# A change to a kernel

A Trainium2 kernel in raw Bass. Each change is traced through the code before it is run; then its result is given, and at the end why.

## The inputs

From the reference program:

~~~python
kernel_name = 'mk_hybrid_d2_jaxref_r8_c460b9'
~~~

The reference program's inputs, by name, type and shape:

~~~text
L0_attn_a_x: float32 [1, 2048, 256]
L0_attn_a_Wq: float32 [256, 256]
L0_attn_a_Wk: float32 [256, 256]
L0_attn_a_Wv: float32 [256, 256]
L0_attn_a_Wo: float32 [256, 256]
L0_attn_b_Wq: float32 [256, 256]
L0_attn_b_Wk: float32 [256, 256]
L0_attn_b_Wv: float32 [256, 256]
L0_attn_b_Wo: float32 [256, 256]
L0_ffn_w_gate: float32 [1024, 256]
L0_ffn_w_up: float32 [1024, 256]
L0_ffn_w_down: float32 [256, 1024]
L1_attn_a_W_attn: float32 [256, 768]
L1_attn_a_W_proj: float32 [256, 256]
L1_attn_a_lambda_q1: float32 [256]
L1_attn_a_lambda_k1: float32 [256]
L1_attn_a_lambda_q2: float32 [256]
L1_attn_a_lambda_k2: float32 [256]
L1_attn_b_Wkv: float32 [256, 64]
L1_attn_b_Wkup: float32 [64, 256]
L1_attn_b_Wvup: float32 [64, 256]
L1_attn_b_Wq: float32 [256, 256]
L1_attn_b_Wqr: float32 [256, 64]
L1_attn_b_Wkr: float32 [64, 64]
L1_attn_b_Wo: float32 [256, 256]
L1_ffn_weight: float32 [256, 256]
L1_ffn_scale: float32 [256]
~~~

## The kernel

This version passes the check below. Parts that the changes do not touch are left out, as marked.

~~~python
from contextlib import ExitStack
import numpy as np
import concourse.bass as bass
from concourse import mybir
F32 = mybir.dt.float32
F32R = mybir.dt.float32r
BF16 = mybir.dt.bfloat16
I32 = mybir.dt.int32
ALU = mybir.AluOpType
ACT = mybir.ActivationFunctionType
AX = mybir.AxisListType
P = 128
T, D, HID = 2048, 256, 1024
H, DH = 16, 16
NB = T // P
CH = 512
NC = T // CH
BPC = CH // P
KD = D // P
HG = 4
NG = H // HG
PARTS = 2
PRODUCTS = ((0, 0), (0, 1), (1, 0))
PAIRS = HG // 2
HALF = P // 2
SROWS = len(PRODUCTS) * DH
MROW = SROWS
KROWS = SROWS + PARTS
ROPE = 64
LATENT = 64
LN_EPS = 1e-5
EPS = 1e-7
LOWEST = -3.0e38
LAMBDA_INIT = 0.2
DIFF_SCALE = (D // H // 2) ** -0.5
MAX_NORM = 0.99
LAG = 2
SETS = 3
RING2 = 3
SLOTS = 2
QRING = 4
VW = DH + 1
CELL = "mspmsp"
CELL_FIRST = "msmspp"
HALVES = CELL.count("p")
LEAD = 3
MTR_AFTER, SUF_DUE, OTR_DUE = 1.4, 0.25, 3.5
class Count:
    def __init__(self, base=0):
        self.base, self.k = base, 0
    def next(self):
        self.k += 1
        return self.base + self.k
class Layer:
    def __init__(self, name, causal, zeros, rope, sem):
        self.name, self.causal, self.zeros, self.rope = name, causal, zeros, rope
        self.cells = [(c, g) for c in range(NC) for g in range(NG)]
        self.units, self.first, self.last = [], [], []
# ... lines 59 to 88 left out
        self.slot_free = s("slot_free")
# ... lines 90 to 98 left out
    def diagonal(self, u):
        n, sb, off = self.units[u]
        return self.causal and sb >= BPC * self.cells[n][0]
    def rope_tile(self, tb, i):
        return (tb % BPC) * (tb // BPC + 1) + i
# ... lines 104 to 146 left out
        self.ring = {}
# ... lines 148 to 150 left out
def build(nc, a, out):
    nc.disable_value_cache = True
    ctx = ExitStack()
    with ctx:
        def sb(name, shape, dt=F32):
            return ctx.enter_context(nc.sbuf_tensor(name, shape, dt))
        def with_rounded(name, shape):
            at = nc.sbuf_base
            return sb(name, shape), nc.alloc_sbuf_tensor_at(name + "R", shape, F32R, offset=at)
        def sem(name):
            return ctx.enter_context(nc.semaphore(name))
        X = sb("X", [P, NB, D])
        HT, HTR = with_rounded("HT", [P, NC, KD, CH])
        ON = HT[:].rearrange("p c k t -> p (c k t)").rearrange("p (b d) -> p b d", d=D)
        VX = sb("VX", [P, NB * H * VW + DH])
        VV = VX[:, 0:NB * H * VW].rearrange("p (b h d) -> p b h d", h=H, d=VW)
        KF, KS = with_rounded("KF", [P, NG * PAIRS * T])
        QF = KF[:, 2 * PAIRS * T:NG * PAIRS * T]
        QR, QS = with_rounded("QR", [P, (QRING - 1) * PAIRS * CH])
        Q_AT = [QS[:, i * PAIRS * CH:(i + 1) * PAIRS * CH] for i in range(QRING - 1)] + [HTR[:, NC - 1].rearrange("p k t -> p (k t)")]
        PF = sb("PF", [P, SETS * HG * CH])
        PT = PF[:].rearrange("p (u j t) -> p u j t", u=SETS, j=HG)
        WA, RSF = with_rounded("WA", [P, 6144])
        WB = sb("WB", [P, 4096])
        WC, WCR = with_rounded("WC", [P, 2816])
        MASK = sb("MASK", [P, CH], BF16)
        JUNK = sb("JUNK", [P, CH], BF16)
        OS = sb("OS", [P, CH])
        IDF = sb("IDF", [P, P])
        ONE = sb("ONE", [P, P])
        LATER = sb("LATER", [P, P])
        MP = sb("MP", [P, NC, HG, BPC])
        MX = sb("MX", [P, 2, HG, BPC])
        NM = sb("NM", [P, HG, PARTS, BPC])
        EM = sb("EM", [P, 2, HG, BPC])
        MR = sb("MR", [P, P])
        RZ = sb("RZ", [P, BPC, HG])
        ST = sb("ST", [P, BPC, 6])
        MV = sb("MV", [P, BPC, 2])
        NW = sb("NW", [P, 8, BPC])
        LAM = sb("LAM", [P, 8])
        QSC = sb("QSC", [P, 1])
        SEL = sb("SEL", [P, 2])
        PS = ctx.enter_context(nc.psum_tensor("PS", [P, 8 * CH], F32))
        bank = lambda b, n=CH, o=0: PS[:, b * CH + o:b * CH + o + n]
        GT = QF[:, 0:4096].rearrange("p (m t) -> p m t", t=CH)
        LNH = QF[:, 4096:6144].rearrange("p (x b d) -> p x b d", x=2, d=D)
        OT = QF[:, 6144:8192].rearrange("p (x k t) -> p x k t", x=2, k=KD)
        TH = PF[:, 0:1024].rearrange("p (x t) -> p x t", x=2)
        TA = PF[:, 1024:2048].rearrange("p (x t) -> p x t", x=2)
        Y2 = PF[:, 2048:3072].rearrange("p (b d) -> p b d", d=D)
        CUM = PF[:, 2048:4096].rearrange("p (x k t) -> p x k t", x=2, k=KD)
        CKV = PF[0:LATENT, 3072:4096].rearrange("p (x t) -> p x t", x=2)
        VH = PF[:, 4096:5120].rearrange("p (k t) -> p k t", k=KD)
        VS = PF[:, 5120:6144].rearrange("p (x t) -> p x t", x=2)
        STG = PF[:, 4096:6144].rearrange("p (x i t) -> p x i t", x=2, i=PARTS)
        COS = QF[0:ROPE, 0:T]
        SIN = QF[0:ROPE, T:2 * T]
        RA = PF[0:ROPE, 1024:2048].rearrange("p (x t) -> p x t", x=2)
        WGT = WA[:, 0:2048].rearrange("p (k m) -> p k m", k=KD)
        WUT = WA[:, 2048:4096].rearrange("p (k m) -> p k m", k=KD)
        WDT = WA[:, 4096:6144].rearrange("p (m d) -> p m d", d=D)
        sq = lambda w, o: w[:, o:o + KD * D].rearrange("p (k n) -> p k n", k=KD)
        W0 = {x: sq(WB, 512 * i) for i, x in enumerate(("q", "k", "v", "o"))}
        WL = {x: sq(WB, 2048 + 512 * i) for i, x in enumerate(("q", "k", "v", "o"))}
        WAT = WB[:, 0:1536].rearrange("p (k n) -> p k n", k=KD)
        W1A = {"q": sq(WB, 1536), "k": sq(WB, 2048), "v": WAT[:, :, 2 * D:3 * D], "o": sq(WB, 2560)}
        HV = H * VW
        FE = WC[:, 0:NC * HV].rearrange("p (c f) -> p c f", f=HV)
        FB = WC[:, NC * HV:(NC + BPC - 1) * HV].rearrange("p (b f) -> p b f", f=HV)
        SUF = WC[:, 7 * HV:8 * HV].rearrange("p (b j d) -> p b j d", b=BPC, j=HG)
        RES = WC[:, 8 * HV:9 * HV].rearrange("p (b j d) -> p b j d", b=BPC, j=HG)
        W2 = {"q": sq(WC, 0), "o": sq(WC, 512)}
        WN = sq(WC, 1024)
        SCALE = WC[:, 1536:1792]
        WKV = WC[:, 1792:1920].rearrange("p (k n) -> p k n", k=KD)
        WQR = [WC[:, 1920 + 128 * i:2048 + 128 * i].rearrange("p (k n) -> p k n", k=KD) for i in range(2)]
        WKR = [WC[0:LATENT, 2176 + 64 * i:2240 + 64 * i] for i in range(2)]
        WKUP = WC[0:LATENT, 2304:2560]
        WVUP = WC[0:LATENT, 2560:2816]
        RS = RSF[:].rearrange("p (i t) -> p i t", t=T)
        XT = X[:].rearrange("p b d -> p (b d)")
        AR = [w[:, n * CH:(n + 1) * CH] for w in (WB, XT) for n in range(8)]
        ROPE_Q, ROPE_K = (0, 0), (1, 2)
        RQ2 = WCR[:, 1792:2816].rearrange("p (x t) -> p x t", x=2)
        NAT = {"gate": QF[:, 0:2048].rearrange("p (m d) -> p m d", d=D),
               "up": QF[:, 2048:4096].rearrange("p (m d) -> p m d", d=D),
               "down": QF[:, 6144:8192].rearrange("p (r m) -> p r m", r=KD)}
        NATL = {x: PF[:, 2048 + 512 * i:2048 + 512 * (i + 1)].rearrange("p (e d) -> p e d", e=KD) for i, x in enumerate(("q", "k", "v", "o"))}
        LV = PF[:, 1024:2048].rearrange("p (i d) -> p i d", d=D)
        SQ = PF[:, 0:1024].rearrange("p (i d) -> p i d", d=D)
        L0 = Layer("a", True, True, False, sem)
        L1 = Layer("b", False, False, False, sem)
        L2 = Layer("c", True, False, True, sem)
        scr = {(L.name, w): nc.dram_tensor(f"parts_{L.name}_{w}", (PARTS, D, T), F32, kind="Internal").ap()
               for L in (L0, L1, L2) for w in "qk"}
        scr_x = nc.dram_tensor("residual", (P, NB, D), F32, kind="Internal").ap()
        scr_r = {w: nc.dram_tensor(f"rope_parts_{w}", (PARTS, ROPE, T), F32, kind="Internal").ap() for w in "qk"}
# ... lines 249 to 253 left out
        w2_in = sem("w2_in")
# ... lines 255 to 258 left out
        d_ready, d_free = sem("d_ready"), sem("d_free")
        a_ready, a_free = sem("a_ready"), sem("a_free")
# ... lines 261 to 263 left out
        ones_in = [sem(f"ones_in{i}") for i in range(4)]
# ... lines 265 to 271 left out
        vc = sem("vc")
        x_done = sem("x_done")
        x_out, x_back = sem("x_out"), sem("x_back")
        mask_low = sem("mask_low")
        att = {"A": L0, "B": L1, "C": L2}
        def each(*kinds):
            return [(k, c) for k in kinds for c in range(NC)]
        def wave(*kinds):
            return [(kinds[i], c) for t in range(2 * len(kinds) + NC) for i in range(len(kinds)) for c in [t - 2 * i] if 0 <= c < NC]
        start = wave("in", "p0")
        start.insert(start.index(("p0", 0)) + 1, ("wt", 0))
        PROGRAM = [("in", start), ("A", None), ("", wave("o0", "ffn", "lin", "ffn") + each("p1")), ("B", None),
                   ("", wave("o1", "hyp", "p2")), ("C", None), ("", wave("o2", "hypout"))]
        HAS_NORM = {"in", "o0", "ffn", "lin", "o1", "hyp", "o2"}
        OUTW = {"o0": W0["o"], "o1": W1A["o"], "o2": W2["o"], "lin": WL["o"]}
        PROJ = {"p0": (L0, W0, T ** -0.5), "p1": (L1, W1A, None), "p2": (L2, W2, (DH + ROPE) ** -0.5)}
        N_TRANSPOSED = 16
        BANKS = {"in": (0, 0), "wt": (0, N_TRANSPOSED), "p0": (4, 2), "p1": (4, 2), "p2": (8, 3), "o0": (2, 2), "o1": (2, 2), "o2": (2, 2),
                 "ffn": (18, 0), "lin": (6, 2), "hyp": (2, 0), "hypout": (2, 0)}
        D_COUNT, A_COUNT, HT_AT = {}, {}, []
        NORM_OF = {}
        d_total, a_total = 0, 0
        for kind, steps in PROGRAM:
            if steps is None:
                D_COUNT[kind], A_COUNT[kind] = d_total, a_total
                continue
            pending = False
            for i, (k, c) in enumerate(steps):
                steps[i] = (k, c, d_total, a_total)
                d_banks, a_banks = BANKS[k]
                d_total += d_banks
                a_total += a_banks
                if k == "wt":
                    wt_done = a_total
                if pending:
                    a_total += KD
                    HT_AT.append(a_total)
                pending = k in HAS_NORM
                if pending:
                    NORM_OF[k, c] = len(HT_AT)
        L_KEY = {"a": "A", "b": "B", "c": "C"}
        block = ctx.enter_context(nc.Block())
        K_DMAS = 16 * 12
        Q_DMAS = 16 * 6
        ROW_DMAS = 16 * HG
        ROPE_DMAS = 16 * 6
        PARTS_ORDER = [("q", 0), ("q", 1), ("k", 0), ("k", 1)]
        N_CONST = 6
        passed = {n: sem(f"passed_{n}") for n in ("sp", "pool", "dve")}
        def settled(name, engine):
            engine.sem_inc(passed[name], 1)
        @block.sync
        def _(sp):
# ... lines 325 to 340 left out
            def parts_to_dram(dst, rows, ready, count):
                n = parts.next() - 1
                sp.wait_ge(ready, count)
                sp.dma_start(dst, STG[0:rows, n % 2, :, :]).then_inc(parts_out[n % 2], 16)
            def one_rows(half, done):
                for h in range(2):
                    dst = KS[HALF * h + MROW:HALF * h + KROWS, half * 2 * PAIRS * T:(half + 1) * 2 * PAIRS * T].bitcast(F32)
                    src = ONE[0:PARTS, :].unsqueeze(1).to_broadcast([PARTS, 2 * PAIRS * NB, P])
                    sp.dma_start(dst.rearrange("i (n t) -> i n t", t=P), src).then_inc(done, 16)
            def project(kind, c, d0):
                L = PROJ[kind][0]
# ... lines 352 to 372 left out
            def head_rows(L, w, i, h, g, t):
                x = scr[L.name, w][i, g * HG * DH:(g + 1) * HG * DH, t]
                return x.rearrange("(r h d) t -> h d r t", h=2, d=DH)[h]
            def load_k(L, half, c, pieces=range(6)):
                t = slice(c * CH, (c + 1) * CH)
                for n in pieces:
                    product, h = n // 2, n % 2
                    row = HALF * h + product * DH
                    for g in (2 * half, 2 * half + 1):
                        x = KS[row:row + DH, g * PAIRS * T:(g + 1) * PAIRS * T].bitcast(F32)
                        sp.dma_start(x.rearrange("d (r t) -> d r t", r=PAIRS)[:, :, t], head_rows(L, "k", PRODUCTS[product][1], h, g, t))\
                            .then_inc(L.k_in[half][c], 16)
            def load_q(L, n):
                c, g = L.cells[n]
                t = slice(c * CH, (c + 1) * CH)
                for product in range(len(PRODUCTS)):
                    for h in range(2):
                        row = HALF * h + product * DH
                        x = Q_AT[L.q_slot[n][0]][row:row + DH].bitcast(F32)
                        sp.dma_start(x.rearrange("d (r t) -> d r t", r=PAIRS), head_rows(L, "q", PRODUCTS[product][0], h, g, t))\
                            .then_inc(L.q_in[L.q_slot[n][0]], 16)
            def parts_in_dram(L, c):
                for i in range(2):
                    sp.wait_ge(parts_out[i], 16 * ((parts_at[L.name, c] + 1 - i) // 2))
            def max_rows(L, n):
                sp.wait_ge(L.slot_free, L.ring["mtr", n])
                settled("sp", sp)
                k = PARTS * BPC
                for j in range(HG):
                    row = HALF * (j % 2) + MROW
                    dst = Q_AT[L.q_slot[n][0]][row:row + PARTS, j // 2 * CH:(j // 2 + 1) * CH].bitcast(F32)
                    sp.dma_start(dst.rearrange("i (n t) -> i n t", t=P), MR[j * k:(j + 1) * k, :]).then_inc(L.max_rows_in, 16)
            def load_rope(L, c, pieces=range(3)):
                if c > 0 and pieces[0] == 0:
                    sp.wait_ge(L.rope_in, c * ROPE_DMAS)
                rq, rk, t = scr_r["q"], scr_r["k"], slice(c * CH, (c + 1) * CH)
                for i in pieces:
                    top, bottom = ((rq[0], rq[1]), (rk[0], rk[0]), (rk[1], rk[1]))[i]
                    sp.dma_start(RS[0:ROPE, i, t].bitcast(F32), top[:, t]).then_inc(L.rope_in, 16)
                    sp.dma_start(RS[ROPE:P, i, t].bitcast(F32), bottom[:, t]).then_inc(L.rope_in, 16)
            def load_rope_q(L, c):
                t = slice(c * CH, (c + 1) * CH)
                sp.dma_start(RQ2[ROPE:P, c % 2, :].bitcast(F32), scr_r["q"][0][:, t]).then_inc(L.rope_q_in[c % 2], 16)
            def attention(L):
                parts_in_dram(L, NC - 1)
                load_k(L, 0, NC - 1)
                if L.rope:
                    load_rope(L, NC - 1)
                    for c in range(2):
                        load_rope_q(L, c)
                one_rows(1, ones_in[1 + "abc".index(L.name)])
                sp.wait_ge(a_free, A_COUNT[L_KEY[L.name]])
                load_q(L, QRING - 1)
                load_k(L, 1, 0)
                if not L.causal:
                    for c in range(1, NC):
                        load_k(L, 1, c)
                for n in range(len(L.cells)):
                    max_rows(L, n)
                    if L.causal and n in (0, 2, 4):
                        load_k(L, 1, n // 2 + 1)
                    for m in range(len(L.cells)):
                        if n > 0 and L.q_after[m] == n - 1:
                            sp.wait_ge(L.score_ready, HG * (L.last[n - 1] + 1))
                            settled("sp", sp)
                            load_q(L, m)
                    if L.rope and n in (NG, 2 * NG):
                        sp.wait_ge(L.score_ready, HG * (L.last[n - 1] + 1))
                        load_rope_q(L, n // NG + 1)
                if L.rope:
                    sp.wait_ge(L.slot_free, L.ring["max", len(L.jobs) - 1])
                    for c in range(NC):
                        b = slice(BPC * c, BPC * (c + 1))
                        sp.dma_start(X[:, b, :], scr_x[:, b, :]).then_inc(x_back, 16)
            sp.wait_ge(const_ready, N_CONST)
            one_rows(0, ones_in[0])
            for kind, steps in PROGRAM:
                if steps is None:
                    attention(att[kind])
                    if kind == "A":
                        sp.wait_ge(L0.slot_free, len(L0.ring))
                        for dst, src in ((W2["q"], km(a["L1b_q"])), (W2["o"], km(a["L1b_o"])), (WN, km(a["hyp_w"])),
                                         (SCALE, a["hyp_scale"].partition_broadcast(P)),
                                         (WKV, km(a["kv"])), (WKUP, a["kup"]), (WVUP, a["vup"])):
                            sp.dma_start(dst, src).then_inc(w2_in, 16)
                        half = ROPE // 2
                        for i in range(2):
                            for h in range(2):
                                o = half * (h if i == 0 else 1 - h)
                                dst = slice(o, o + half)
                                src = slice(half * h, half * (h + 1))
                                sp.dma_start(WQR[i][:, :, dst], km(a["qr"])[:, :, src]).then_inc(w2_in, 16)
                                sp.dma_start(WKR[i][:, dst], a["kr"][:, src]).then_inc(w2_in, 16)
                    continue
                for k, c, d0, a0 in steps:
                    if (k, c) == ("p1", 0):
                        sp.wait_ge(l1w_free, 1)
                        sp.dma_start(WAT, km(a["attn"])).then_inc(w1_in, 16)
                        sp.dma_start(W1A["o"], km(a["proj"])).then_inc(w1_in, 16)
                    if (k, c) == ("p2", 0):
                        sp.wait_ge(L1.pv_done, L1.n_unit)
                        sp.dma_start(COS, a["cos"]).then_inc(rope_tab_in, 16)
                        sp.dma_start(SIN, a["sin"]).then_inc(rope_tab_in, 16)
                    if k in PROJ:
                        project(k, c, d0)
                    if k == "p2":
                        sp.wait_ge(norm_ready, NORM_OF["hyp", c] + 1)
                        b = slice(BPC * c, BPC * (c + 1))
                        sp.dma_start(scr_x[:, b, :], X[:, b, :]).then_inc(x_out, 16)
# ... lines 482 to 490 left out
            def link(ins):
                ins.then_inc(gp, 1)
                pool.wait_ge(gp, order.next())
            consts = Count()
            def constant(ins):
                ins.then_inc(const_ready, 1)
                pool.wait_ge(const_ready, consts.next())
# ... lines 498 to 512 left out
                def add(dst, x, y):
                    g_.tensor_tensor(dst, x, y, ALU.add).then_inc(L0.suffix_ready, 1)
                    pool.wait_ge(L0.suffix_ready, chain.next())
# ... lines 516 to 527 left out
            def attention(L):
                chain = Count()
                for u, (n, sb_, off) in enumerate(L.units):
                    if L.zeros and u == L.first[n] and n % NG == 0:
                        later_sums(n // NG, chain)
                    if L.diagonal(u):
                        for j in range(HG):
                            tile = PT[:, u % SETS, j, off:off + P]
                            pool.wait_ge(L.exp_done, HG * u + j + 1)
                            g_.affine_select(out=tile, in_=tile, compare_op=ALU.is_ge, fill=0.0, base=0,
                                             pattern=[[1, P]], channel_multiplier=-1).then_inc(L.mask_done, 1)
# ... lines 539 to 558 left out
        def _(pe):
            mm = nc.tensor.matmul
            nd, na = Count(), Count()
            def d_bank():
                n = nd.next() - 1
                if n >= 4:
                    pe.wait_ge(d_free, n - 3)
                return n % 4
            def a_bank():
                n = na.next() - 1
                if n >= 4:
                    pe.wait_ge(a_free, n - 3)
                return 4 + n % 4
            def over_k(dst, left, right, n=KD):
                for k in range(n):
                    ins = mm(dst, left(k), right(k), start=k == 0, stop=k == n - 1)
                return ins
            def rope_product(dst, left, l0, m, right, r0, n, start=True):
                for r in range(PARTS):
                    ins = mm(dst, RS[:, left[r], l0:l0 + m], RS[:, right[r], r0:r0 + n], start=start and r == 0, stop=r == PARTS - 1)
                return ins
            def weight_transposes():
                pe.wait_ge(w_nat_in, 16 * 7)
                for w in ("gate", "up"):
                    for k in range(KD):
                        for m0 in range(0, HID // P, 4):
                            b = a_bank()
                            for i in range(4):
                                ins = nc.tensor.transpose(bank(b, P, i * P), NAT[w][:, m0 + i, k * P:(k + 1) * P], IDF[:])
                            ins.then_inc(a_ready, 1)
                for m in range(0, HID // P, 2):
                    b = a_bank()
                    for i in range(4):
                        ins = nc.tensor.transpose(bank(b, P, i * P), NAT["down"][:, i % 2, (m + i // 2) * P:(m + i // 2 + 1) * P], IDF[:])
                    ins.then_inc(a_ready, 1)
                for w in ("q", "k", "v", "o"):
                    b = a_bank()
                    for i in range(4):
                        ins = nc.tensor.transpose(bank(b, P, i * P), NATL[w][:, i % 2, (i // 2) * P:(i // 2 + 1) * P], IDF[:])
                    ins.then_inc(a_ready, 1)
            def norm_transposes(n):
                pe.wait_ge(norm_ready, n + 1)
                for k in range(KD):
                    b = a_bank()
                    for i in range(BPC):
                        ins = nc.tensor.transpose(bank(b, P, i * P), LNH[:, n % 2, i, k * P:(k + 1) * P], IDF[:])
                    ins.then_inc(a_ready, 1)
            def token_major(left, right, n_k, ring, ready, wide=2):
                for h in range(BPC // 2):
                    b = ring()
                    for i in range(2):
                        ins = over_k(bank(b, D, i * D), lambda k: left(k, 2 * h + i), right, n_k)
                    ins.then_inc(ready, 1)
            def main(k, c, d0, a0):
# ... lines 613 to 615 left out
                ht = lambda kk: HT[:, c, kk, :]
                blk = lambda i: slice(i * P, (i + 1) * P)
                if k not in ("o0", "o1", "o2"):
                    pe.wait_ge(a_free, HT_AT[norm_of[c]])
                if k in ("p0", "p1"):
                    L, W, _ = PROJ[k]
                    if (k, c) == ("p0", 0):
# ... lines 623 to 625 left out
                    for w, e in PARTS_ORDER:
                        b = d_bank()
                        over_k(bank(b), lambda kk: W[w][:, kk, e * P:(e + 1) * P], ht).then_inc(d_ready, 1)
                    token_major(lambda kk, i: HT[:, c, kk, blk(i)], lambda kk: W["v"][:, kk, :], KD, a_bank, a_ready)
                if k == "p2":
                    L, W, _ = PROJ[k]
                    b = a_bank()
                    over_k(bank(b)[0:LATENT], lambda kk: WKV[:, kk, :], ht).then_inc(a_ready, 1)
                    latent_done = na.k
                    for e in range(KD):
# ... lines 636 to 641 left out
                    for i in range(2):
                        b = d_bank()
                        over_k(bank(b)[0:ROPE], lambda kk: WQR[i][:, kk, :], ht).then_inc(d_ready, 1)
                    for i in range(2):
                        b = d_bank()
                        mm(bank(b)[0:ROPE], WKR[i], CKV[:, c % 2, :], start=True, stop=True).then_inc(d_ready, 1)
                    token_major(lambda kk, i: CKV[:, c % 2, blk(i)], lambda kk: WVUP, 1, a_bank, a_ready)
                if k in ("o0", "o1", "o2"):
                    for kk in range(KD):
                        b = a_bank()
                        for i in range(BPC):
                            ins = nc.tensor.transpose(bank(b, P, i * P), ON[:, BPC * c + i, kk * P:(kk + 1) * P], IDF[:])
                        ins.then_inc(a_ready, 1)
                    pe.wait_ge(a_free, na.k)
                    token_major(lambda kk, i: OT[:, c % 2, kk, blk(i)], lambda kk: OUTW[k][:, kk, :], KD, d_bank, d_ready)
                if k == "ffn":
                    for m in range(HID // P):
                        for W in (WGT, WUT):
                            b = d_bank()
                            over_k(bank(b), lambda kk: W[:, kk, m * P:(m + 1) * P], ht).then_inc(d_ready, 1)
                    for h in range(BPC // 2):
                        b = d_bank()
                        for i in range(2):
                            for m in range(HID // P):
                                if h == 0 and i == 0:
                                    pe.wait_ge(d_free, d0 + 2 * m + 2)
                                ins = mm(bank(b, D, i * D), GT[:, m, blk(2 * h + i)], WDT[:, m, :], start=m == 0, stop=m == HID // P - 1)
                        ins.then_inc(d_ready, 1)
                if k == "lin":
                    for e in range(KD):
                        for w in ("v", "k", "q"):
                            b, ready = (a_bank(), a_ready) if w == "v" else (d_bank(), d_ready)
                            over_k(bank(b), lambda kk: WL[w][:, kk, e * P:(e + 1) * P], ht).then_inc(ready, 1)
                    pe.wait_ge(d_free, d0 + 2 * KD)
                    token_major(lambda kk, i: VH[:, kk, blk(i)], lambda kk: OUTW[k][:, kk, :], KD, d_bank, d_ready)
                if k in ("hyp", "hypout"):
                    token_major(lambda kk, i: HT[:, c, kk, blk(i)], lambda kk: WN[:, kk, :], KD, d_bank, d_ready)
            def attention(L):
                pe.wait_ge(d_free, D_COUNT[L_KEY[L.name]])
                pe.wait_ge(a_free, A_COUNT[L_KEY[L.name]])
                pe.wait_ge(const_ready, N_CONST)
                pe.wait_ge(ones_in[0], 16 * 2)
                keys = lambda g, r: (g * PAIRS + r) * T
                loaded = set()
                for step in L.steps:
                    if step in L.ring:
                        n = L.ring[step]
                        if n > SLOTS:
                            pe.wait_ge(L.slot_free, n - SLOTS)
                        slot = (n - 1) % SLOTS * 2
                    if step[0] == "ar":
# ... lines 693 to 780 left out
                pe.wait_ge(L.slot_free, len(L.ring))
                pe.wait_ge(L.out_saved, len(L.cells))
            pe.wait_ge(const_ready, 1)
            norms = Count()
            norm_of = {}
            for kind, steps in PROGRAM:
# ... lines 787 to 790 left out
                if kind == "" and steps[0][0] == "o1":
                    pe.wait_ge(w2_in, 16 * 15)
                for k, c, d0, a0 in steps:
                    if k != "in":
                        main(k, c, d0, a0)
                    if pending is not None:
                        norm_transposes(pending)
                    pending = norms.next() - 1 if k in HAS_NORM else None
                    if pending is not None:
                        norm_of[c] = pending
                assert pending is None
            assert (nd.k, na.k) == (d_total, a_total)
        @block.scalar
        def _(act):
# ... lines 805 to 807 left out
            def take(dst, src_of, scale=1.0, rows=P):
                n = na.next() - 1
                act.wait_ge(a_ready, n + 1)
                src = src_of(4 + n % 4)
                if scale == 1.0:
                    return sc.copy(dst, src)
                return sc.mul(dst, src, scale)
            def weight_copies():
                for w in (WGT, WUT):
                    for k in range(KD):
                        for m in range(2):
                            take(w[:, k, m * CH:(m + 1) * CH], bank).then_inc(a_free, 1)
                for m in range(4):
                    take(WDT[:, 2 * m:2 * m + 2, :], lambda b: bank(b).rearrange("p (m d) -> p m d", d=D)).then_inc(a_free, 1)
                for w in ("q", "k", "v", "o"):
                    take(WL[w], lambda b: bank(b).rearrange("p (k e) -> p k e", k=KD)).then_inc(a_free, 1)
            def main(k, c, d0, a0):
                if k == "wt":
                    weight_copies()
                if k == "lin":
                    for e in range(KD):
                        n = c_v.next()
                        if n > 2:
                            act.wait_ge(v_used, n - 2)
                        take(VS[:, n % 2, :], bank).then_inc(a_free, 1)
                if k in ("o0", "o1", "o2"):
                    for kk in range(KD):
                        take(OT[:, c % 2, kk, :], bank, 1.0 - LAMBDA_INIT if k == "o1" else 1.0).then_inc(a_free, 1)
                if k == "p2":
                    take(CKV[:, c % 2, :], lambda b: bank(b)[0:LATENT]).then_inc(a_free, 1)
                if k in ("p0", "p1", "p2"):
                    for h in range(2):
                        b0 = BPC * c + 2 * h
                        take(VV[:, b0:b0 + 2, :, 0:DH], lambda b: bank(b).rearrange("p (b h d) -> p b h d", h=H, d=DH)).then_inc(a_free, 1)
                if k == "ffn":
                    for m in range(HID // P):
                        n = c_tanh.next()
                        act.wait_ge(d_ready, d0 + 2 * m + 1)
                        if n > 2:
                            act.wait_ge(d_free, gates[n - 3])
                        gates.append(d0 + 2 * m + 1)
                        sc.activation(TH[:, n % 2, :], bank((d0 + 2 * m) % 4), ACT.Tanh, scale=0.5).then_inc(tanh_ready, 1)
                if k in ("hyp", "hypout"):
                    act.wait_ge(n2_ready, c_n2.next())
                    sc.activation(NW[:, 5, :], NW[:, 4, :], ACT.Tanh).then_inc(n2_tanh, 1)
            def norm_copies(c):
                for k in range(KD):
                    take(HT[:, c, k, :], bank).then_inc(a_free, 1)
            def attention(L):
                for step in L.steps:
                    if step[0] == "score":
                        _, u, r = step
                        n, sb_, off = L.units[u]
                        for j in (2 * r, 2 * r + 1):
                            e = HG * u + j
                            act.wait_ge(L.score_ready, e + 1)
                            if j == 0 and u >= SETS:
                                act.wait_ge(L.pv_done, u - SETS + 1)
                            sc.activation(PT[:, u % SETS, j, off:CH], bank(4 + e % RING2, CH - off), ACT.Exp).then_inc(L.exp_done, 1)
                        if L.zeros and u == L.first[n] and r == 0:
                            act.wait_ge(L.neg_ready, n + 1)
                            sc.activation(EM[:, n % 2], MX[:, n % 2], ACT.Exp, scale=-1.0).then_inc(L.weight_done, 1)
                    if step[0] == "pv" and step[2] == HALVES - 1 and step[1] in L.last:
                        n = L.last.index(step[1])
                        act.wait_ge(L.pv_done, step[1] + 1)
                        if n > 0:
                            act.wait_ge(L.slot_ready, L.ring["otr", n - 1])
                        sc.copy(OS[:], bank(7)).then_inc(L.out_saved, 1)
            gates = []
            for kind, steps in PROGRAM:
                if steps is None:
                    L = att[kind]
                    if kind == "A":
                        act.wait_ge(lam_dots, 1)
                        sc.activation(LAM[:, 2:4], LAM[:, 4:6], ACT.Exp).then_inc(lam_exp, 1)
                    attention(L)
                    continue
                pending = None
                for k, c, d0, a0 in steps:
                    main(k, c, d0, a0)
                    if pending is not None:
                        norm_copies(pending)
                    pending = c if k in HAS_NORM else None
        @block.vector
        def _(dve):
            v = nc.vector
# ... lines 894 to 896 left out
            def link(*ins):
                for i in ins:
                    i.then_inc(vc, 1)
                    order.k += 1
                dve.wait_ge(vc, order.k)
            def bank_in():
                n = nd.next() - 1
                dve.wait_ge(d_ready, n + 1)
                return n % 4
            def rsqrt(dst, src, tmp):
                link(v.tensor_scalar(dst.bitcast(I32), src.bitcast(I32), 1, None, ALU.logical_shift_right))
                link(v.tensor_scalar(dst.bitcast(I32), dst.bitcast(I32), -1.0, float(0x5F3759DF), ALU.mult, ALU.add))
                for _ in range(3):
                    link(v.scalar_tensor_tensor(out=tmp, in0=dst, scalar=-0.5, in1=src, op0=ALU.mult, op1=ALU.mult))
                    link(v.tensor_tensor(tmp, tmp, dst, ALU.mult))
                    link(v.scalar_tensor_tensor(out=dst, in0=tmp, scalar=1.5, in1=dst, op0=ALU.add, op1=ALU.mult))
            norms = Count()
            def norm(c):
                n = norms.next() - 1
                link(*[v.bn_stats(ST[:, i, :], X[:, BPC * c + i, :]) for i in range(BPC)])
                link(*[v.bn_aggr(MV[:, i, :], ST[:, i, :]) for i in range(BPC)])
                link(v.tensor_scalar(NW[:, 0, :], MV[:, :, 1], LN_EPS, None, ALU.add))
                rsqrt(NW[:, 1, :], NW[:, 0, :], NW[:, 2, :])
                if n >= 2:
                    dve.wait_ge(a_free, HT_AT[n - 2])
                for i in range(BPC):
                    ins = v.tensor_scalar(LNH[:, n % 2, i, :], X[:, BPC * c + i, :], MV[:, i, 0:1], NW[:, 1, i:i + 1],
                                          ALU.subtract, ALU.mult)
                ins.then_inc(norm_ready, 1)
            def residual(c):
                for h in range(2):
                    b = bank_in()
                    x = X[:, BPC * c + 2 * h:BPC * c + 2 * h + 2, :]
                    ins = v.tensor_tensor(x, bank(b).rearrange("p (b d) -> p b d", d=D), x, ALU.add)
                    ins.then_inc(d_free, 1)
                    order_x(ins)
            def order_x(ins):
                dve.wait_ge(d_free, nd.k)
            def parts(rows, n):
                if n >= 2:
                    dve.wait_ge(parts_out[n % 2], 16 * (n // 2))
                link(v.tensor_copy(STG[0:rows, n % 2, 0, :].bitcast(F32R), TH[0:rows, n % 2, :]))
                v.tensor_tensor(STG[0:rows, n % 2, 1, :], TH[0:rows, n % 2, :], STG[0:rows, n % 2, 0, :], ALU.subtract)\
                    .then_inc(rope_parts_ready, 1)
# ... lines 941 to 1038 left out
                def clink(ins):
                    ins.then_inc(L.chain, 1)
                    dve.wait_ge(L.chain, chain.next())
# ... lines 1042 to 1115 left out
            def lambdas():
                dve.wait_ge(lam_in, 16 * 5)
                link(*[v.tensor_tensor_reduce(out=SQ[:, i, :], in0=LV[:, 2 * i, :], in1=LV[:, 2 * i + 1, :], scale=1.0, scalar=0.0,
                                              op0=ALU.mult, op1=ALU.add, accum_out=LAM[:, i:i + 1]) for i in range(2)])
                v.tensor_copy(LAM[:, 4:6], LAM[:, 0:2]).then_inc(lam_dots, 1)
                dve.wait_ge(lam_exp, 1)
                link(v.tensor_tensor(LAM[:, 6:7], LAM[:, 2:3], LAM[:, 3:4], ALU.subtract))
                link(v.tensor_scalar(LAM[:, 6:7], LAM[:, 6:7], LAMBDA_INIT, -DIFF_SCALE, ALU.add, ALU.mult))
                link(v.tensor_scalar(LAM[:, 7:8], SEL[:, 0:1], DIFF_SCALE, None, ALU.mult))
                v.scalar_tensor_tensor(out=QSC[:], in0=SEL[:, 1:2], scalar=LAM[:, 6:7], in1=LAM[:, 7:8], op0=ALU.mult,
                                       op1=ALU.add).then_inc(lam_done, 1)
            for kind, steps in PROGRAM:
                if steps is None:
                    if kind == "A":
                        dve.wait_ge(const_ready, N_CONST)
                        lambdas()
                    attention(att[kind])
                    continue
                for k, c, d0, a0 in steps:
                    if k == "in":
                        dve.wait_ge(x_ins[c], 16)
                    else:
                        main(k, c, d0, a0)
                    if k in HAS_NORM:
                        norm(c)
    return nc
_NAMES = {"x": "L0_attn_a_x", "L0a_q": "L0_attn_a_Wq", "L0a_k": "L0_attn_a_Wk", "L0a_v": "L0_attn_a_Wv", "L0a_o": "L0_attn_a_Wo",
# ... lines 1143 to 1148 left out
def _shape_constants():
    inv = (1.0 / np.power(np.float32(10000.0), np.arange(0, ROPE, 2, dtype=np.float32) / np.float32(ROPE))).astype(np.float32)
    angle = np.outer(inv, np.arange(T, dtype=np.float32)).astype(np.float32)
    cos, sin = np.cos(angle).astype(np.float32), np.sin(angle).astype(np.float32)
    first = (np.arange(P) % DH < DH // 2).astype(np.float32)
    return {"cos": np.concatenate([cos, cos]), "sin": np.concatenate([-sin, sin]), "rows": np.stack([first, 1 - first], 1)}
def kernel(**inputs):
    import concourse.bacc as bacc
    from concourse.bass_utils import run_bass_kernel_spmd
    nc = bacc.Bacc("TRN2", target_bir_lowering=False, num_devices=1)
    given = {k: np.ascontiguousarray(inputs[n]) for k, n in _NAMES.items()}
    given.update(_shape_constants())
    arrays = {f"in_{k}": np.ascontiguousarray(x) for k, x in given.items()}
    aps = {k: nc.dram_tensor(f"in_{k}", x.shape, mybir.dt.from_np(x.dtype), kind="ExternalInput").ap() for k, x in given.items()}
    out = nc.dram_tensor("out_0", (1, T, D), F32, kind="ExternalOutput").ap()
    build(nc, aps, out)
    return run_bass_kernel_spmd(nc, [arrays], core_ids=[0]).results[0]["out_0"]
~~~

## The check

Each version is built for the chip and then run in the instruction-level simulator with its race detector on. The run must end, and the outputs must be finite and agree with the reference within bounds. A version can fail by a data race, a semaphore race, a deadlock, NaN or inf, wrong values, a read of memory that it has not written, or a refusal by the build. The simulator fills memory that was never written with NaN and refuses most reads of bytes that still belong to an earlier tile.

## Change 1, to the kernel above

~~~diff
--- before.py
+++ after.py
@@ -193,6 +193,9 @@
         SEL = sb("SEL", [P, 2])
         PS = ctx.enter_context(nc.psum_tensor("PS", [P, 8 * CH], F32))
         bank = lambda b, n=CH, o=0: PS[:, b * CH + o:b * CH + o + n]
+        WGU = [KS[:, i * 4096:(i + 1) * 4096] for i in range(2)]
+        HTL = [QS[:, i * KD * CH:(i + 1) * KD * CH].rearrange("p (k t) -> p k t", k=KD) for i in range(3)]
+        HTL.append(WCR[:, 0:KD * CH].rearrange("p (k t) -> p k t", k=KD))
         GT = QF[:, 0:4096].rearrange("p (m t) -> p m t", t=CH)
         LNH = QF[:, 4096:6144].rearrange("p (x b d) -> p x b d", x=2, d=D)
         OT = QF[:, 6144:8192].rearrange("p (x k t) -> p x k t", x=2, k=KD)
@@ -273,6 +276,8 @@
         x_done = sem("x_done")
         x_out, x_back = sem("x_out"), sem("x_back")
         mask_low = sem("mask_low")
+        wgu_high, wgu_ready = sem("wgu_high"), sem("wgu_ready")
+        ht_free = {"a": a_free, "d": d_free}
         att = {"A": L0, "B": L1, "C": L2}
         def each(*kinds):
             return [(k, c) for k in kinds for c in range(NC)]
@@ -283,6 +288,7 @@
         PROGRAM = [("in", start), ("A", None), ("", wave("o0", "ffn", "lin", "ffn") + each("p1")), ("B", None),
                    ("", wave("o1", "hyp", "p2")), ("C", None), ("", wave("o2", "hypout"))]
         HAS_NORM = {"in", "o0", "ffn", "lin", "o1", "hyp", "o2"}
+        SPLIT = {"o0": 0, "lin": 2}
         OUTW = {"o0": W0["o"], "o1": W1A["o"], "o2": W2["o"], "lin": WL["o"]}
         PROJ = {"p0": (L0, W0, T ** -0.5), "p1": (L1, W1A, None), "p2": (L2, W2, (DH + ROPE) ** -0.5)}
         N_TRANSPOSED = 16
@@ -295,7 +301,7 @@
             if steps is None:
                 D_COUNT[kind], A_COUNT[kind] = d_total, a_total
                 continue
-            pending = False
+            pending = None
             for i, (k, c) in enumerate(steps):
                 steps[i] = (k, c, d_total, a_total)
                 d_banks, a_banks = BANKS[k]
@@ -303,10 +309,13 @@
                 a_total += a_banks
                 if k == "wt":
                     wt_done = a_total
-                if pending:
+                if pending in SPLIT:
+                    d_total += KD
+                    HT_AT.append(("d", d_total))
+                elif pending:
                     a_total += KD
-                    HT_AT.append(a_total)
-                pending = k in HAS_NORM
+                    HT_AT.append(("a", a_total))
+                pending = k if k in HAS_NORM else None
                 if pending:
                     NORM_OF[k, c] = len(HT_AT)
         L_KEY = {"a": "A", "b": "B", "c": "C"}
@@ -413,6 +422,19 @@
             def load_rope_q(L, c):
                 t = slice(c * CH, (c + 1) * CH)
                 sp.dma_start(RQ2[ROPE:P, c % 2, :].bitcast(F32), scr_r["q"][0][:, t]).then_inc(L.rope_q_in[c % 2], 16)
+            def hyperbolic_weights():
+                for dst, src in ((W2["q"], km(a["L1b_q"])), (W2["o"], km(a["L1b_o"])), (WN, km(a["hyp_w"])),
+                                 (SCALE, a["hyp_scale"].partition_broadcast(P)),
+                                 (WKV, km(a["kv"])), (WKUP, a["kup"]), (WVUP, a["vup"])):
+                    sp.dma_start(dst, src).then_inc(w2_in, 16)
+                half = ROPE // 2
+                for i in range(2):
+                    for h in range(2):
+                        o = half * (h if i == 0 else 1 - h)
+                        dst = slice(o, o + half)
+                        src = slice(half * h, half * (h + 1))
+                        sp.dma_start(WQR[i][:, :, dst], km(a["qr"])[:, :, src]).then_inc(w2_in, 16)
+                        sp.dma_start(WKR[i][:, dst], a["kr"][:, src]).then_inc(w2_in, 16)
             def attention(L):
                 parts_in_dram(L, NC - 1)
                 load_k(L, 0, NC - 1)
@@ -427,6 +449,8 @@
                 if not L.causal:
                     for c in range(1, NC):
                         load_k(L, 1, c)
+                if L is L1:
+                    hyperbolic_weights()
                 for n in range(len(L.cells)):
                     max_rows(L, n)
                     if L.causal and n in (0, 2, 4):
@@ -449,20 +473,6 @@
             for kind, steps in PROGRAM:
                 if steps is None:
                     attention(att[kind])
-                    if kind == "A":
-                        sp.wait_ge(L0.slot_free, len(L0.ring))
-                        for dst, src in ((W2["q"], km(a["L1b_q"])), (W2["o"], km(a["L1b_o"])), (WN, km(a["hyp_w"])),
-                                         (SCALE, a["hyp_scale"].partition_broadcast(P)),
-                                         (WKV, km(a["kv"])), (WKUP, a["kup"]), (WVUP, a["vup"])):
-                            sp.dma_start(dst, src).then_inc(w2_in, 16)
-                        half = ROPE // 2
-                        for i in range(2):
-                            for h in range(2):
-                                o = half * (h if i == 0 else 1 - h)
-                                dst = slice(o, o + half)
-                                src = slice(half * h, half * (h + 1))
-                                sp.dma_start(WQR[i][:, :, dst], km(a["qr"])[:, :, src]).then_inc(w2_in, 16)
-                                sp.dma_start(WKR[i][:, dst], a["kr"][:, src]).then_inc(w2_in, 16)
                     continue
                 for k, c, d0, a0 in steps:
                     if (k, c) == ("p1", 0):
@@ -596,13 +606,13 @@
                     for i in range(4):
                         ins = nc.tensor.transpose(bank(b, P, i * P), NATL[w][:, i % 2, (i // 2) * P:(i // 2 + 1) * P], IDF[:])
                     ins.then_inc(a_ready, 1)
-            def norm_transposes(n):
+            def norm_transposes(n, split):
                 pe.wait_ge(norm_ready, n + 1)
                 for k in range(KD):
-                    b = a_bank()
+                    b = d_bank() if split else a_bank()
                     for i in range(BPC):
                         ins = nc.tensor.transpose(bank(b, P, i * P), LNH[:, n % 2, i, k * P:(k + 1) * P], IDF[:])
-                    ins.then_inc(a_ready, 1)
+                    ins.then_inc(d_ready if split else a_ready, 1)
             def token_major(left, right, n_k, ring, ready, wide=2):
                 for h in range(BPC // 2):
                     b = ring()
@@ -616,7 +626,8 @@
                 ht = lambda kk: HT[:, c, kk, :]
                 blk = lambda i: slice(i * P, (i + 1) * P)
                 if k not in ("o0", "o1", "o2"):
-                    pe.wait_ge(a_free, HT_AT[norm_of[c]])
+                    ring, count = HT_AT[norm_of[c][0]]
+                    pe.wait_ge(ht_free[ring], count)
                 if k in ("p0", "p1"):
                     L, W, _ = PROJ[k]
                     if (k, c) == ("p0", 0):
@@ -655,10 +666,19 @@
                     pe.wait_ge(a_free, na.k)
                     token_major(lambda kk, i: OT[:, c % 2, kk, blk(i)], lambda kk: OUTW[k][:, kk, :], KD, d_bank, d_ready)
                 if k == "ffn":
+                    if norm_of[c] == (NORM_OF["o0", 0], "o0"):
+                        pe.wait_ge(wgu_ready, 8)
+                    low = HTL[SPLIT[norm_of[c][1]] + c % 2]
                     for m in range(HID // P):
-                        for W in (WGT, WUT):
+                        for w in range(2):
                             b = d_bank()
-                            over_k(bank(b), lambda kk: W[:, kk, m * P:(m + 1) * P], ht).then_inc(d_ready, 1)
+                            for kk in range(KD):
+                                o = w * 2048 + kk * HID + m * P
+                                high, rest = WGU[0][:, o:o + P], WGU[1][:, o:o + P]
+                                mm(bank(b), high, HTR[:, c, kk, :], start=kk == 0, stop=False)
+                                mm(bank(b), high, low[:, kk, :], start=False, stop=False)
+                                ins = mm(bank(b), rest, HTR[:, c, kk, :], start=False, stop=kk == KD - 1)
+                            ins.then_inc(d_ready, 1)
                     for h in range(BPC // 2):
                         b = d_bank()
                         for i in range(2):
@@ -794,8 +814,8 @@
                     if k != "in":
                         main(k, c, d0, a0)
                     if pending is not None:
-                        norm_transposes(pending)
-                    pending = norms.next() - 1 if k in HAS_NORM else None
+                        norm_transposes(pending[0], pending[1] in SPLIT)
+                    pending = (norms.next() - 1, k) if k in HAS_NORM else None
                     if pending is not None:
                         norm_of[c] = pending
                 assert pending is None
@@ -864,6 +884,9 @@
                             if j == 0 and u >= SETS:
                                 act.wait_ge(L.pv_done, u - SETS + 1)
                             sc.activation(PT[:, u % SETS, j, off:CH], bank(4 + e % RING2, CH - off), ACT.Exp).then_inc(L.exp_done, 1)
+                        if L.zeros and n == len(L.cells) - 1 and r == 1 and u - L.first[n] < 8:
+                            w = slice((u - L.first[n]) * CH, (u - L.first[n] + 1) * CH)
+                            sc.copy(WGU[0][:, w], WA[:, w]).then_inc(wgu_high, 1)
                         if L.zeros and u == L.first[n] and r == 0:
                             act.wait_ge(L.neg_ready, n + 1)
                             sc.activation(EM[:, n % 2], MX[:, n % 2], ACT.Exp, scale=-1.0).then_inc(L.weight_done, 1)
@@ -887,7 +910,7 @@
                     main(k, c, d0, a0)
                     if pending is not None:
                         norm_copies(pending)
-                    pending = c if k in HAS_NORM else None
+                    pending = c if k in HAS_NORM and k not in SPLIT else None
         @block.vector
         def _(dve):
             v = nc.vector
@@ -918,11 +941,22 @@
                 link(v.tensor_scalar(NW[:, 0, :], MV[:, :, 1], LN_EPS, None, ALU.add))
                 rsqrt(NW[:, 1, :], NW[:, 0, :], NW[:, 2, :])
                 if n >= 2:
-                    dve.wait_ge(a_free, HT_AT[n - 2])
+                    ring, count = HT_AT[n - 2]
+                    dve.wait_ge(ht_free[ring], count)
                 for i in range(BPC):
                     ins = v.tensor_scalar(LNH[:, n % 2, i, :], X[:, BPC * c + i, :], MV[:, i, 0:1], NW[:, 1, i:i + 1],
                                           ALU.subtract, ALU.mult)
                 ins.then_inc(norm_ready, 1)
+            def split(c, low):
+                banks = [bank_in() for _ in range(KD)]
+                link(*[v.tensor_copy(HTR[:, c, k, :], bank(b)) for k, b in enumerate(banks)])
+                for k, b in enumerate(banks):
+                    v.tensor_tensor(low[:, k, :], bank(b), HT[:, c, k, :], ALU.subtract).then_inc(d_free, 1)
+            def split_weights():
+                for i in range(8):
+                    w = slice(i * CH, (i + 1) * CH)
+                    dve.wait_ge(wgu_high, i + 1)
+                    v.tensor_tensor(WGU[1][:, w], WA[:, w], WGU[0][:, w].bitcast(F32), ALU.subtract).then_inc(wgu_ready, 1)
             def residual(c):
                 for h in range(2):
                     b = bank_in()
@@ -1130,12 +1164,18 @@
                         dve.wait_ge(const_ready, N_CONST)
                         lambdas()
                     attention(att[kind])
+                    if kind == "A":
+                        split_weights()
                     continue
+                pending = None
                 for k, c, d0, a0 in steps:
                     if k == "in":
                         dve.wait_ge(x_ins[c], 16)
                     else:
                         main(k, c, d0, a0)
+                    if pending is not None:
+                        split(pending[0], HTL[SPLIT[pending[1]] + pending[0] % 2])
+                    pending = (c, k) if k in SPLIT else None
                     if k in HAS_NORM:
                         norm(c)
     return nc
~~~

### Trace

1. Hunks in order.
 - New views: `WGU` over `KS` columns 0:4096 and 4096:8192; `HTL[0..2]` over `QS` (1024 columns each); `HTL[3]` over `WCR[:, 0:1024]`.
 - New semaphores `wgu_high`, `wgu_ready`; map `ht_free`.
 - `SPLIT` moves the transposes after `o0` and `lin` from the a ring to the d ring; `HT_AT` holds (ring, count) pairs.
 - The w2 loads move from the end of layer A into `attention(L1)`.
 - PE: `norm_transposes` chooses a ring; `ffn` gate and up products become three F32R matmuls per kk.
 - ACT: `sc.copy(WGU[0][:, w], WA[:, w])` in the last cell of layer A; no norm copies for split norms.
 - DVE: `split`, `split_weights`, and the changed wait in `norm`.

2. Ring counts. Does the count loop match the engines? In the loop, step i adds its own banks, then the pending norm's KD = 2. PE runs `main`, then `norm_transposes(pending)`. DVE runs `main`, then `split`, then `norm`. ACT skips split norms. For (o0,0) at d_total = D, step (o0,1) takes the next two d banks, then the two transposes take two more, and `HT_AT` is ("d", D+6), counting the two of (o0,0). `d_free` rises in the same sequence: residual twice, split twice. The final assertion on `nd.k, na.k` counts the same additions.

3. Can the d ring jam? `split` takes two banks before freeing either; the ring has four, and PE issues both transposes without needing those two freed. `norm(n)` waits for the count of n-2, whose split ran on DVE one step earlier, before `norm(n-1)`. PE's wait in `ffn` on ("d", count) refers to a split finished after the following step's main. In the wave, (o0,0) is at t=0 and (ffn,0) at t=2, so (o0,1) and (o0,2) stand between them. No cycle appears.

4. Reuse of `HTL`. `HTL[0]` serves c = 0 and 2. At t=2 the order is (o0,2), (ffn,0). `split` for (o0,2) runs after DVE's main of (ffn,0), by which time the gate and up matmuls of chunk 0 have raised `d_ready`, and the transposes of (o0,2) follow them on PE. A middle trip, t=3, gives (o0,3), (ffn,1), the same. For `lin`, t=6 gives (lin,2), then the second (ffn,0), and `HTL[2]` is safe likewise. t=7 closes (lin,3) behind (ffn,1).

5. Who else holds those bytes? `QS` slots held layer A queries; PE's transposes after A follow all score matmuls, and matmuls complete in program order per the Trainium skill's TensorE page, so the `d_ready` wait covers them. `HTL[3]` lies over `FE`. PE leaves A after `pe.wait_ge(L.slot_free, len(L.ring))`; the internals of `later_sums` are left out, so its last reads are not guessed at. The moved w2 DMAs into `WC` come after `parts_in_dram(L, NC - 1)` of layer B, which needs the p1 projections, issued on PE after every `ffn`. The `w2_in` total is 7 + 4·2 = 15, matching `16 * 15` before o1.

6. Operand legality. `over_k` is replaced by F32R against F32R operands in every product: `WGU` from `KS`, `HTR`, `HTL`. Each output is 512 fp32, one bank. Only the first of the six matmuls has `start`, only the last has `stop`. `split` reads one PSUM tensor with one SBUF tensor, which the PSUM page permits.

7. Does the ffn read weights that are complete? Layer A's last cell is (3,3), n = 15; causal, with 16 units of key blocks, so u - first = 0..7 gives eight copies of 512, 4096 columns. `split_weights` waits `wgu_high` 1..8 and raises `wgu_ready` to 8, and PE waits for 8 at the first `ffn`. `WA[:, 0:4096]` is `WGT` and `WUT`, with offset `w * 2048 + kk * HID + m * P`, which agrees with the (k m) layout.

8. Is the ACT copy early? It overwrites `KS[:, 0:4096]`, which `keys(g, r) = (g * PAIRS + r) * T` makes group 0. Its last score use is cell 12; ACT has waited for a score of cell 15, later on PE. `WGU[1]` is group 1, last used in cell 13, and DVE writes it after its attention. The score order is sound, subject to the left-out PE lines.

9. What else lived in those columns? `KS` rows 48:50 and 112:114 are not keys: `MROW = SROWS = 48`, `KROWS = 50`. `one_rows` fills them with ones, and `max_rows` places the max parts at the same rows of the query tile, so a score gains the max term times those ones. For half 0, columns 0:8192, the only printed call is `one_rows(0, ones_in[0])`, before the PROGRAM loop. For half 1, each layer calls `one_rows(1, ones_in[1 + ...])`, since `QF` tenants overwrite it.

10. Does the new code spare those rows? `WGU = [KS[:, ...]]` spans all 128 partitions. ACT writes weight values into rows 48, 49, 112, 113 of columns 0:4096, and DVE writes residuals of rounding there in 4096:8192. 

11. Are they restored before layer B? `load_k` writes rows `HALF * h + product * DH` for DH = 16: 0..47 and 64..111, never 48 or 49. `ones_in` has four entries: 0 for the single call and 1, 2, 3 for half 1 of layers a, b, c. PE's gate is still `pe.wait_ge(ones_in[0], 16 * 2)`, met since the start. `project` is partly left out, but the diff adds nothing to it, and no printed line counts a second fill. So the ones of half 0 are gone in layers B and C.

12. Effect. In group 0 the max term is multiplied by gate and up weights, which differ from key to key, rather than by 1. The shift then no longer cancels between numerator and sum: each probability is scaled by exp(max · weight). In group 1 the multiplier is a rounding residual, near zero, so the subtraction is almost absent; softmax cancels that unless scores are large. All bytes are written and finite, and the overwriting is ordered, so no race or NaN need arise. The heads of group 0 in layers B and C come out wrong.

13. Weighing. Rings, buffer reuse, legality and the weight handshake close. The lost ones rows are certain on every schedule, and nothing ahead of them stops the run. The forecast is finite wrong outputs; the doubt is whether the size of the error in one group exceeds the bounds, and a smaller one is an overflow of unshifted exponentials.

Verdict before the run: it gives wrong values (chance of passing: 8 in 100).

### Result

The version read memory that it had not written, or went out of bounds.

~~~text
RuntimeError: Attempt to read data for sbuf tensor HT (id: 7) accessed memory that's potentially conflicting with
  - HTR_49 (line 159, 
~~~

## Trying a fix

The message names a read through `HT` (id 7) of bytes held under `HTR_49`; line 159, its allocation in `with_rounded`, follows, and the text is cut after the comma. Both names share one offset. The new `split` writes `HTR[:, c, k, :]`, waits through `link`, then subtracts `HT[:, c, k, :]`. The order is right; the name is not. The change's `split_weights` does it properly: `WGU[0][:, w].bitcast(F32)` keeps the writer's tensor. `split` must read `HTR` with the same bitcast; writing through `HT` as F32 instead would lose the rounding. Other printed reads keep the writer's name. Behind this stands the loss found in steps 9 to 12: half 0's ones. They must be refilled once every `ffn` has read `WGU`, and counted before layer B's scores.

~~~diff
--- before.py
+++ after.py
@@ -444,4 +444,6 @@
                         load_rope_q(L, c)
                 one_rows(1, ones_in[1 + "abc".index(L.name)])
+                if L is L1:
+                    one_rows(0, ones_in[0])
                 sp.wait_ge(a_free, A_COUNT[L_KEY[L.name]])
                 load_q(L, QRING - 1)
@@ -701,5 +703,5 @@
                 pe.wait_ge(a_free, A_COUNT[L_KEY[L.name]])
                 pe.wait_ge(const_ready, N_CONST)
-                pe.wait_ge(ones_in[0], 16 * 2)
+                pe.wait_ge(ones_in[0], 16 * (2 if L is L0 else 4))
                 keys = lambda g, r: (g * PAIRS + r) * T
                 loaded = set()
@@ -952,5 +954,5 @@
                 link(*[v.tensor_copy(HTR[:, c, k, :], bank(b)) for k, b in enumerate(banks)])
                 for k, b in enumerate(banks):
-                    v.tensor_tensor(low[:, k, :], bank(b), HT[:, c, k, :], ALU.subtract).then_inc(d_free, 1)
+                    v.tensor_tensor(low[:, k, :], bank(b), HTR[:, c, k, :].bitcast(F32), ALU.subtract).then_inc(d_free, 1)
             def split_weights():
                 for i in range(8):
~~~

The subtraction now reads the rounded values under the name that wrote them, so the refusal should go. The refill follows `parts_in_dram(L, NC - 1)`, hence the p1 products and every `ffn`; two more DMAs bring `ones_in[0]` to 64, which layers B and C await, while A still awaits 32. `load_k` writes other rows. The remaining risk is a left-out reader of `FE` or `KS` racing with the new tenants, or a further hidden fault; passing is likelier than not. Chance of passing: 77 in 100.

The patched version passed the check.

The pass confirms that the patched version builds, ends and agrees with the reference; it was not run on a chip. The bitcast quiets the check and leaves the subtraction as it was, while the refill cures a real loss; no run tested either repair alone. The shared `ones_in[0]` is sound: its added increments come after layer A's wait for 32. That the refill follows every `ffn` rests partly on left-out lines of `project`.

## Why change 1 failed

The deciding rule comes from the check and the message: for most reads in this simulator, bytes last written through one of two tensors that share them must be read through that one, however well the two accesses are ordered. Before the change, the printed norm copies wrote `HT[:, c, k, :]` and the products read `HT`, so the names agreed.

For that read only the checker objects: by the code, a chip would fetch the same bytes after the wait, and the repair leaves the arithmetic alone.

The lost ones rows are a fault of the program itself. A row filled once and read by later layers allows no tenant, unless it is filled again and awaited.

The trace in hindsight. Step 6 stopped short, though what it states is true. It passed `split` with "reads one PSUM tensor with one SBUF tensor" and checked the engine rule alone; it never asked under which name the bytes at `HT[:, c, k, :]` were last written. The line just above, which writes `HTR`, and the `.bitcast(F32)` in `split_weights` and in the DMA destinations on `KS` showed the convention before the run. Step 13's "nothing ahead of them stops the run" was therefore false: this read comes in the o0 phase, before layer B.

Steps 9 to 11 found a second fault that the code supports, and the patched version refills those rows. No run had the bitcast without the refill, so the wrong values that step 12 forecast remain an argument, not a measurement.

To carry over. Where two tensors share bytes, check that each read, old or new, uses the name under which those bytes were last written, with a bitcast where the dtype differs; a wait between the two accesses does not satisfy this simulator.
